# A change to a kernel

A Trainium2 kernel in raw Bass. Each change is traced through the code before it is run; then its result is given, and at the end why.

## The inputs

From the reference program:

~~~python
kernel_name = 'mk_conv_preact_d4_conv_nhwc32_r2_df3bb2'
~~~

The reference program's inputs, by name, type and shape:

~~~text
x: float32 [32, 32, 32, 32]
L0_conv_weight: float32 [1, 32, 32, 32, 32, 9]
L0_conv_bias_p: float32 [1, 32, 32, 32]
L0_conv_gamma: float32 [32]
L0_conv_beta: float32 [32]
L1_conv_weights: float32 [32, 32, 32, 32, 3, 3]
L2_conv_weight: float32 [1, 32, 32, 32, 32, 9]
L2_conv_bias_p: float32 [1, 32, 32, 32]
L2_conv_gamma: float32 [32]
L2_conv_beta: float32 [32]
L3_conv_weight: float32 [32, 32, 560, 32]
L3_conv_idx_a: int32 [496]
L3_conv_idx_b: int32 [496]
~~~

## The kernel

This version passes the check below. Parts that the changes do not touch are left out, as marked.

~~~python
from contextlib import ExitStack
import concourse.bass as bass
from concourse import mybir
F32 = mybir.dt.float32
F16 = mybir.dt.float16
BF16 = mybir.dt.bfloat16
I32 = mybir.dt.int32
ALU = mybir.AluOpType
ACT = mybir.ActivationFunctionType
X = mybir.AxisListType.X
P = 128
B = C = H = W = 32
G = 4
V = 32 // G
TAPS = 3
STATE = V * W * B
BLOCK = W * B
BLOCKS = 8
PIECES = 4
COLS = W // PIECES
CHUNKS = BLOCKS * PIECES
KINDS = 3
REACH = TAPS * C
CHUNK = KINDS * COLS * REACH
PIECE = COLS * B
ABS_DVE = 2048
SLOTS = 8
FIRST_SLOT = (0, 0, 4)
FRONT = 8
XSLOTS = 4
GN_COUNT = C * H * 2
BN_COUNT = B * H * W
GN_EPS = 1e-5
BN_EPS = 1e-5
HALF_SCALE = 1024.0
MASKS = 2
PAIRS = W * (W - 1) // 2
FEATS = 2 * W + PAIRS
PT = 4
TILED = PT * P
SQUARES = TILED - PAIRS
C4 = 4
NK = V * C // C4
POS = G * C4
FCOL = POS * B
PART = C * B
KPART = C // C4
GROUP = 4
NGROUP = NK // GROUP
WSLOTS = 4
WSTEP = PT * POS * W
HALF = GROUP // 2
GT = GROUP * PT
GCOLS = GROUP * C4 * B
OWN = HALF * C4 * W
ASLOTS = 2
BSLOTS = 4
FSLOTS = 8
LSLOTS = 3
TILES = NK * PT
def build(nc, x, w_conv, bias, gamma_beta, w_pairs, w_own, mats, sel_rows, sel_index, out):
    ctx = ExitStack()
    with ctx:
        def sb(name, shape, dt):
            return ctx.enter_context(nc.sbuf_tensor(name, shape, dt))
        def sem(name):
            return ctx.enter_context(nc.semaphore(name))
        def sems(name, n):
            return [sem(f"{name}{i}") for i in range(n)]
        state_a = sb("state_a", [P, STATE + BLOCK], F32)
        state_b = sb("state_b", [P, STATE + BLOCK], F32)
# ... lines 72 to 75 left out
        nothing = sb("nothing", [P, PIECE], F32)[:, :]
# ... lines 77 to 79 left out
        mats_sb = sb("mats_sb", [P, 5, P], F32)
        same_half, everywhere, same_channel, same_pair, identity = (mats_sb[:, n, :] for n in range(5))
        stats = sb("stats", [P, 6, 512], F32)
        red = stats[:, 0:2, :]
        mean, rstd, tmp_a, tmp_b = (stats[:, n, :] for n in range(2, 6))
        MB = BLOCKS * B
        sums = stats[:, 0:2, :].rearrange("p s n -> p (s n)")
        sums_sq = state_a[:, STATE:STATE + BLOCK]
        abs_sums = sb("abs_sums", [P, 2 * CHUNKS], F32)
        row_sums = sb("row_sums", [P, BLOCKS * W], F32)
        square_sums = sb("square_sums", [P, 2 * BLOCKS], F32)
        abs_sum = sb("abs_sum", [P, 1], F32)
        sc = sb("sc", [P, 32], F32)
# ... lines 93 to 98 left out
        sq_row = as_f32[:, 3 * CHUNK // 2:3 * CHUNK // 2 + BLOCK].rearrange("p (h n) -> p h n", h=2)
# ... lines 100 to 102 left out
        first = SLOTS // 2 * CHUNK
# ... lines 104 to 106 left out
        first = 4 * OWN + 2 * GCOLS
# ... lines 108 to 113 left out
        BESIDE = (FSLOTS + LSLOTS) * FCOL
        xn = state_b[:, BESIDE:BESIDE + 2 * PART].rearrange("p (s n) -> p s n", s=2)
        psum = ctx.enter_context(nc.psum_tensor("psum", [P, 8, 512], F32))
        x_in = sems("x_in", BLOCKS)
        consts_in = sem("consts_in")
        mats_in = sem("mats_in")
# ... lines 120 to 131 left out
        centred = sem("centred")
        xn_made = sem("xn_made")
        hi_made = sem("hi_made")
        front_made = sem("front_made")
        norm_made = sems("norm_made", 3)
        squares = sems("squares", 4)
        gn_red = sems("gn_red", 4)
        gn_acc = sems("gn_acc", 4)
        gn_sums = sems("gn_sums", 4)
        gn_ready = sems("gn_ready", 4)
        row_squared = sem("row_squared")
        row_summed = sem("row_summed")
        state_done = sems("state_done", 3)
# ... lines 145 to 152 left out
        masks_made = sems("masks_made", 2)
        masked = sems("masked", 2)
# ... lines 155 to 158 left out
        dve_chain = sem("dve_chain")
# ... lines 160 to 179 left out
        def blk(t, m):
            return t[:, m * BLOCK:(m + 1) * BLOCK]
        def rows_of(t, e):
            return t[:, e * 512:(e + 1) * 512]
        def normed(layer, m, j):
            aux = states[layer][1]
            first = (m + 1) * BLOCK + j * PIECE
            return aux[:, first:first + PIECE]
        def at(e):
            return (e % 2, e // 2) if e < FRONT else divmod(e, PIECES)
        def order(m, j):
            return 2 * j + m if m < 2 else PIECES * m + j
        def needed(n):
            m, j = divmod(n, PIECES)
            return order(min(m + 1, BLOCKS - 1), j)
        def slot(layer, n):
            return (n + FIRST_SLOT[layer]) % (PIECES if layer == 1 else SLOTS)
        def loads(layer, n):
            if layer == 0:
                return n // SLOTS + 1
            if layer == 1:
                return CHUNKS // SLOTS + n // PIECES + 1
            early = CHUNKS // SLOTS + (CHUNKS // PIECES if slot(2, n) < PIECES else 0)
            return early + n // SLOTS + 1
        def wait_normed(eng, layer, e):
            if layer == 1 and e < FRONT:
                eng.wait_ge(front_made, FRONT + e + 1)
            else:
                eng.wait_ge(norm_made[layer], e + 1 - (FRONT if layer == 1 else 0))
        def normalise(eng, layer, e):
            m, j = at(e)
            st = states[layer][0]
            old = st[:, m * BLOCK + j * PIECE:m * BLOCK + (j + 1) * PIECE]
            new = normed(layer, m, j) if layer == 1 else xn_ring[:, e % XSLOTS, :]
            if layer < 2:
                old, new = (t.rearrange("p (s b) -> p s b", b=B) for t in (old, new))
                m_op, r_op = (t[:, m * B:(m + 1) * B].unsqueeze(1).to_broadcast([P, COLS, B]) for t in (mean, rstd))
            else:
                old, new = (t.rearrange("p (q t b) -> p q t b", t=2, b=B) for t in (old, new))
                m_op, r_op = (t[:, j * PIECE // 2:(j + 1) * PIECE // 2].rearrange("p (q b) -> p q b", b=B)
                              .unsqueeze(2).to_broadcast([P, COLS // 2, 2, B]) for t in (mean, rstd))
            return (lambda: eng.tensor_tensor(new, old, m_op, ALU.subtract)), (lambda: eng.tensor_tensor(new, new, r_op, ALU.mult))
        def halves(layer, e):
            m, j = at(e)
            return normed(layer, m, j).bitcast(F16).rearrange("p (k n) -> p k n", k=2)
        @block.sync
        def _(sp):
            def load_weights(layer, n):
                s = slot(layer, n)
                sp.dma_start(wring[:, s, :], w_conv[layer][n]).then_inc(w_in[s], 16)
            def load_pairs(k):
                sp.dma_start(wpairs[:, k % WSLOTS, :], w_pairs[k]).then_inc(pairs_in[k % WSLOTS], 16)
            def load_own(grp, half):
                sp.dma_start(own_w[:, half, :, :], w_own[grp, half]).then_inc(own_in[half], 16)
            def signed(n):
                sp.wait_ge(signs_made, n + 1)
                sp.wait_ge(abs_made, n + 1)
            for m in range(BLOCKS):
                sp.dma_start(blk(state_a, m), blk(x, m)).then_inc(x_in[m], 16)
            sp.dma_start(mats_sb[:, :, :], mats).then_inc(mats_in, 16)
            for n in range(CHUNKS):
                if n >= SLOTS:
                    signed(n - SLOTS)
# ... lines 243 to 298 left out
        def _(pool):
            for dst, src in [(sel_i, sel_index), (row_id[:, :], sel_rows), (gb_sb[:, :], gamma_beta),
                             (bias_sb[0][:, :], bias[0]), (bias_sb[1][:, :], bias[1])]:
                pool.dma_start(dst, src).then_inc(consts_in, 16)
            pool.memset(nothing, 0.0).then_inc(nothing_set, 1)
            centre = [0]
            def xn_of(layer, e, made):
                if layer != 1:
                    pool.wait_ge(norm_made[layer], e - XSLOTS + 1)
                sub, mul = normalise(pool, layer, e)
                sub().then_inc(centred, 1)
                centre[0] += 1
                pool.wait_ge(centred, centre[0])
                mul().then_inc(made, 1)
            def low_half(layer, e):
                pool.wait_ge(hi_made, CHUNKS * (layer // 2) + e + 1)
                hv = halves(layer, e)
                pool.tensor_tensor(hv[:, 1, :], xn_ring[:, e % XSLOTS, :], hv[:, 0, :], ALU.subtract).then_inc(norm_made[layer], 1)
            def copy_near(layer, n):
                m, j = divmod(n, PIECES)
                wait_normed(pool, layer, order(m, j))
                if n >= PIECES:
                    pool.wait_ge(conv_done, CHUNKS * layer + n - PIECES + 1)
                dst, src = near[:, j, :], normed(layer, m, j)
                if layer != 1:
                    dst, src = dst.bitcast(F16), src.bitcast(F16)
                pool.tensor_copy(dst, src).then_inc(near_made, 1)
            for layer in range(3):
                pool.wait_ge(gn_ready[layer], 1)
                ready = 0
                for n in range(CHUNKS):
                    upto = min(CHUNKS, needed(n) + 3)
                    for e in range(ready, upto):
                        if e >= FRONT:
                            xn_of(layer, e, norm_made[1] if layer == 1 else xn_made)
                        if layer != 1 and e:
                            low_half(layer, e - 1)
                        if layer != 1 and e == CHUNKS - 1:
# ... lines 337 to 339 left out
            def copy_ring(k):
                if k % (2 * GROUP) == 0:
                    pool.wait_ge(parts_in[k // GROUP // 2], 16 * 4 * G)
                if k >= GROUP:
                    pool.wait_ge(gathered, (k - GROUP + 1) * PT)
                pool.tensor_copy(ring[:, k % GROUP, :].rearrange("p (g n) -> p g n", g=G),
                                 parts[:, k // KPART % 2, :, k % KPART * C4 * B:(k % KPART + 1) * C4 * B]).then_inc(ring_made, 1)
            def copy_own(grp):
                pool.wait_ge(part_made, grp // 2 + 1)
                if grp:
                    pool.wait_ge(own_used, 2 * grp)
                pool.tensor_copy(own_x, xn[:, grp // 2 % 2, grp % 2 * GCOLS:(grp % 2 + 1) * GCOLS]).then_inc(own_copied, 1)
            m_op, r_op = (t[:, 0:B].unsqueeze(1).to_broadcast([P, C, B]) for t in (mean, rstd))
            def normalise_part(i):
                if i >= 2:
                    pool.wait_ge(squared, 2 * (i - 1))
                    pool.wait_ge(hi_split, i - 1)
                    pool.wait_ge(lo_split, i - 1)
                    pool.wait_ge(own_copied, 2 * (i - 1))
                dst, src = (t.rearrange("p (c b) -> p c b", b=B) for t in (xn[:, i % 2, :], state_a[:, i * PART:(i + 1) * PART]))
                pool.tensor_tensor(dst, src, m_op, ALU.subtract).then_inc(part_centred, 1)
                pool.wait_ge(part_centred, i)
                pool.tensor_tensor(dst, dst, r_op, ALU.mult).then_inc(part_made, 1)
# ... lines 363 to 372 left out
        CONSTS = 16 * 5
        @block.scalar
        def _(act):
            def take_root(out, inv, nth):
                act.wait_ge(inverse, nth)
                act.activation(out, inv, ACT.Sqrt).then_inc(root, 1)
            def square(layer):
                st, aux = states[layer]
                for m in range(BLOCKS):
                    if layer == 0:
                        act.wait_ge(x_in[m], 16)
                    else:
                        act.wait_ge(state_done[0], m + 1)
                    act.activation(blk(aux, m), blk(st, m), ACT.Square).then_inc(squares[layer], 1)
            def sign_of(layer, n):
                done = CHUNKS * (layer // 2) + n
                act.wait_ge(w_in[slot(layer, n)], 16 * loads(layer, n))
                if done:
                    act.wait_ge(signs_made, done)
                act.activation(unused[:, :], wring[:, slot(layer, n), ABS_DVE:], ACT.Abs, accum_out=abs_sums[:, CHUNKS + n:CHUNKS + n + 1])
                act.activation(signs[:, n % PIECES, :], wring[:, slot(layer, n), :], ACT.Sign).then_inc(signs_made, 1)
            def high_half(layer, e):
                if e < FRONT:
                    act.wait_ge(front_made, FRONT * layer + e + 1)
                else:
                    act.wait_ge(xn_made, (CHUNKS - FRONT) * (layer // 2) + e - FRONT + 1)
                act.activation(halves(layer, e)[:, 0, :], xn_ring[:, e % XSLOTS, :], ACT.Copy).then_inc(hi_made, 1)
            def load_beyond(layer, n):
                m, j = divmod(n, PIECES)
                wait_normed(act, layer, needed(n))
                for quad, other in ((0, m + 1), (G - 1, m - 1)):
                    q = slice(quad * C, (quad + 1) * C)
                    src = normed(layer, other, j)[q, :] if 0 <= other < BLOCKS else nothing[q, :]
                    act.dma_start(beyond[q, j, :], src).then_inc(beyond_in[j], 16)
            def used(layer, n):
                if n >= PIECES:
                    act.wait_ge(conv_done, CHUNKS * layer + n - PIECES + 1)
            def square_half(layer, e):
                m = layer // 2
                if e or m:
                    act.wait_ge(rows_squared, 2 * BLOCKS * m + e)
                act.wait_ge(bank_free[e % 2], 1 + BLOCKS * layer + e // 2 + 1)
                act.activation(sq_out, rows_of(states[layer][1], e), ACT.Square,
                               accum_out=square_sums[:, e:e + 1]).then_inc(rows_squared, 1)
            def square_row(e):
                act.wait_ge(bank_free[e % 2], 1 + BLOCKS + e // 2 + 1)
                if e >= 2:
                    act.wait_ge(row_summed, e - 1)
                act.activation(sq_row[:, e % 2, :], rows_of(state_b, e), ACT.Square).then_inc(row_squared, 1)
            act.wait_ge(nothing_set, 1)
            for layer in range(3):
# ... lines 424 to 429 left out
                if layer == 2:
                    act.wait_ge(conv_done, CHUNKS * 2)
                    act.wait_ge(row_summed, 2 * BLOCKS)
                if layer != 1:
                    for n in range(2):
                        sign_of(layer, n)
                width = MB if layer < 2 else 512
                take_root(rstd[:, 0:width], tmp_a[:, 0:width], (1, 3, 4)[layer])
                if layer == 1:
                    for n in range(CHUNKS):
                        m, j = divmod(n, PIECES)
# ... lines 441 to 444 left out
                                       [:, 2 * j:2 * j + 2, PIECES * m:PIECES * (m + 1), :], ACT.Copy).then_inc(rest_made, 1)
                        if n > PIECES and j in (1, 2):
                            square_row(2 * (m - 1) + j - 1)
                    for e in range(2 * BLOCKS - 2, 2 * BLOCKS):
                        square_row(e)
                    continue
                m2 = layer // 2
                ready = 0
                for n in range(CHUNKS):
                    upto = min(CHUNKS, needed(n) + 3)
                    for e in range(ready, upto):
                        high_half(layer, e)
                    ready = max(ready, upto)
                    used(layer, n)
                    load_beyond(layer, n)
# ... lines 460 to 462 left out
                        square_half(layer, 2 * (n // PIECES - 1) + n % PIECES - 1)
                for e in range(2 * BLOCKS - 2, 2 * BLOCKS):
                    square_half(layer, e)
                take_root(sc[:, 11:12], sc[:, 15:16], (2, 0, 5)[layer])
                for m in range(BLOCKS):
                    act.wait_ge(bn_affine[m2], m + 1)
                    act.activation(blk(scratch, m), blk(scratch, m), ACT.Relu,
                                   accum_out=relu_sums[:, m:m + 1]).then_inc(relu_made[m2], 1)
                for m in range(MASKS, BLOCKS):
                    act.wait_ge(relu_made[m2], m + 1)
                    act.activation(blk(scratch, m), blk(scratch, m), ACT.Sign).then_inc(masks_made[m2], 1)
            for i in range(V):
                act.wait_ge(transposed, i + 1)
                act.activation(blk(state_b, i), blk(state_a, i), ACT.Square).then_inc(squares[3], 1)
            take_root(rstd[:, 0:B], tmp_a[:, 0:B], 6)
            def high(i):
                act.wait_ge(part_made, i + 1)
                if i >= 2:
                    act.wait_ge(parts_in[i - 2], 16 * 4 * G)
                act.activation(hi_lo[:, i % 2, 0, :], xn[:, i % 2, :], ACT.Copy, scale=HALF_SCALE).then_inc(hi_split, 1)
            def square_own(grp):
                act.wait_ge(part_made, grp // 2 + 1)
                if grp:
                    act.wait_ge(own_used, 2 * grp)
                act.activation(own_xsq, xn[:, grp // 2 % 2, grp % 2 * GCOLS:(grp % 2 + 1) * GCOLS],
                               ACT.Square).then_inc(squared, 1)
# ... lines 489 to 503 left out
        def _(dve):
            chain = [0]
            def link(ins):
                chain[0] += 1
                ins.then_inc(dve_chain, 1)
                dve.wait_ge(dve_chain, chain[0])
            def inverse_root(out, var, tmp, eps, nth):
                link(dve.tensor_scalar(var, var, eps, None, ALU.add))
                dve.reciprocal(tmp, var).then_inc(inverse, 1)
                dve.wait_ge(root, nth)
                link(dve.tensor_tensor(tmp, out, out, ALU.mult))
                link(dve.tensor_tensor(tmp, tmp, var, ALU.mult))
                link(dve.tensor_scalar(tmp, tmp, -0.5, 1.5, ALU.mult, ALU.add))
                link(dve.tensor_tensor(out, out, tmp, ALU.mult))
            dve.memset(sc[:, :], 0.0).then_inc(bank_free[0], 1)
            dve.memset(abs_sums[:, :], 0.0).then_inc(sums_cleared, 1)
            dve.memset(row_sums[:, 0:1], 0.0).then_inc(bank_free[1], 1)
            dve.memset(row_sums[:, 1:2], 0.0).then_inc(result_made, 2)
            dve.wait_ge(consts_in, CONSTS)
            dve.tensor_scalar(sel[:, :], sel_i, row_id[:, 0:1], None, ALU.is_equal).then_inc(sel_made, 1)
            def sum_rows(side, src, m, layer):
                dve.tensor_reduce(red[:, side, m * B:(m + 1) * B], blk(src, m).rearrange("p (h b) -> p b h", b=B), X,
                                  ALU.add).then_inc(gn_red[layer], 1)
            for layer in range(3):
                st, scratch = states[layer]
                if layer < 2:
                    for m in range(BLOCKS + 1):
                        if layer == 0 and m < BLOCKS:
                            dve.wait_ge(x_in[m], 16)
                            sum_rows(0, st, m, 0)
                        if m:
                            dve.wait_ge(squares[layer], m)
                            sum_rows(1, scratch, m - 1, layer)
                dve.wait_ge(gn_sums[layer], 1)
                width = MB if layer < 2 else 512
                total, total_sq = psum[:, 4, 0:width], psum[:, 5, 0:width]
                mn, rs, ta, tb = (t[:, 0:width] for t in (mean, rstd, tmp_a, tmp_b))
                link(dve.tensor_scalar(mn, total, 1.0 / GN_COUNT, None, ALU.mult))
                link(dve.tensor_tensor(ta, mn, mn, ALU.mult))
                link(dve.scalar_tensor_tensor(tb, total_sq, 1.0 / GN_COUNT, ta, ALU.mult, ALU.subtract))
                inverse_root(rs, tb, ta, GN_EPS, (1, 3, 4)[layer])
                dve.tensor_scalar(rs, rs, 1.0 if layer == 1 else HALF_SCALE, None, ALU.mult).then_inc(gn_ready[layer], 1)
                dve.wait_ge(gn_ready[layer], 1)
                for e in range(FRONT):
                    if layer != 1 and e >= XSLOTS:
                        dve.wait_ge(norm_made[layer], e - XSLOTS + 1)
                    sub, mul = normalise(dve, layer, e)
                    link(sub())
                    mul().then_inc(front_made, 1)
                if layer == 1:
                    link(dve.memset(sums, 0.0))
                    link(dve.memset(sums_sq, 0.0))
                    for e in range(2 * BLOCKS):
                        m, h = divmod(e, 2)
                        cols = slice(h * 512, (h + 1) * 512)
                        dve.wait_ge(conv_done, CHUNKS + PIECES * m + 3 + h)
                        dve.transpose(rows_of(scratch, e).rearrange("p (w b) -> p w b", b=B),
                                      psum[:, h, :].rearrange("p (w o) -> p w o", o=C)).then_inc(bank_free[h], 1)
                        dve.wait_ge(bank_free[h], 1 + BLOCKS + m + 1)
                        link(dve.tensor_tensor(sums[:, cols], sums[:, cols], rows_of(scratch, e), ALU.add))
                        dve.wait_ge(row_squared, e + 1)
                        dve.tensor_tensor(sums_sq[:, cols], sums_sq[:, cols], sq_row[:, h, :], ALU.add).then_inc(row_summed, 1)
                        dve.wait_ge(row_summed, e + 1)
                    continue
                m2 = layer // 2
# ... lines 569 to 572 left out
                def evacuate(e):
                    m, h = divmod(e, 2)
                    raw = rows_of(scratch, e).rearrange("p (w b) -> p w b", b=B)
                    dve.wait_ge(conv_done, CHUNKS * layer + PIECES * m + 3 + h)
                    dve.transpose(raw, psum[:, h, :].rearrange("p (w o) -> p w o", o=C)).then_inc(bank_free[h], 1)
                    dve.wait_ge(bank_free[h], 1 + BLOCKS * layer + m + 1)
                    dve.tensor_reduce(row_sums[:, e * 16:(e + 1) * 16], raw, X, ALU.add).then_inc(rows_summed, 1)
# ... lines 580 to 605 left out
                dve.scalar_tensor_tensor(sc[:, 3:4], sc[:, 24:25], sc[:, 0:1], sc[:, 23:24], ALU.mult,
                                         ALU.add).then_inc(bn_sums_in[m2], 1)
                dve.wait_ge(bn_sums[m2], 1)
                link(dve.tensor_scalar(sc[:, 6:8], psum[:, 4, 8:10], 1.0 / BN_COUNT, None, ALU.mult))
                link(dve.tensor_tensor(sc[:, 8:9], sc[:, 6:7], sc[:, 6:7], ALU.mult))
                link(dve.tensor_tensor(sc[:, 10:11], sc[:, 7:8], sc[:, 8:9], ALU.subtract))
                inverse_root(sc[:, 11:12], sc[:, 10:11], sc[:, 15:16], BN_EPS, 2 + 3 * m2)
                link(dve.tensor_tensor(sc[:, 4:5], sc[:, 11:12], gb_sb[:, 2 * m2:2 * m2 + 1], ALU.mult))
                link(dve.tensor_tensor(sc[:, 12:13], sc[:, 4:5], sc[:, 6:7], ALU.mult))
                link(dve.tensor_tensor(sc[:, 5:6], gb_sb[:, 2 * m2 + 1:2 * m2 + 2], sc[:, 12:13], ALU.subtract))
# ... lines 616 to 625 left out
                dve.wait_ge(relu_made[m2], BLOCKS)
                dve.tensor_reduce(sc[:, 13:14], relu_sums[:, :], X, ALU.add).then_inc(relu_red[m2], 1)
                dve.wait_ge(relu_total[m2], 1)
                link(dve.tensor_scalar(sc[:, 14:15], psum[:, 4, 24:25], 1.0 / (BN_COUNT * C), None, ALU.mult))
                for m in range(BLOCKS):
                    if m < MASKS:
                        dve.wait_ge(masked[m2], m + 1)
                    else:
                        dve.wait_ge(masks_made[m2], m - MASKS + 1)
                    dve.scalar_tensor_tensor(blk(st, m), blk(scratch, m), sc[:, 14:15], blk(st, m),
                                             ALU.mult, ALU.add).then_inc(state_done[layer], 1)
# ... lines 637 to 648 left out
            link(dve.tensor_scalar(mn, red[:, 0, 0:B], 1.0 / GN_COUNT, None, ALU.mult))
            link(dve.tensor_tensor(ta, mn, mn, ALU.mult))
            link(dve.scalar_tensor_tensor(tb, psum[:, 5, 0:B], 1.0 / GN_COUNT, ta, ALU.mult, ALU.subtract))
            inverse_root(rs, tb, ta, GN_EPS, 6)
            m_op, r_op = (t.unsqueeze(1).to_broadcast([P, C, B]) for t in (mn, rs))
            first, old = (t.rearrange("p (c b) -> p c b", b=B) for t in (xn[:, 0, :], state_a[:, 0:PART]))
            link(dve.tensor_tensor(first, old, m_op, ALU.subtract))
            dve.tensor_tensor(first, first, r_op, ALU.mult).then_inc(part_made, 1)
            def low(i):
                dve.wait_ge(part_made, i + 1)
                dve.wait_ge(hi_split, i + 1)
                dve.scalar_tensor_tensor(hi_lo[:, i % 2, 1, :], xn[:, i % 2, :], HALF_SCALE, hi_lo[:, i % 2, 0, :],
                                         ALU.mult, ALU.subtract).then_inc(lo_split, 1)
            def add_result(half):
                dve.wait_ge(mixed, (half + 1) * HALF * PT)
                cols = slice(half * HALF * C4 * B, (half + 1) * HALF * C4 * B)
                dve.tensor_tensor(state_a[:, cols], psum[:, 6 + half % 2, 0:HALF * C4 * B], state_a[:, cols], ALU.add
                                  ).then_inc(result_made, 1)
# ... lines 667 to 681 left out
        def _(pe):
            def conv(layer, it, j, started):
                binary = layer != 1
                pe.wait_ge(near_made, it * PIECES + (CHUNKS * layer + j + 1))
                pe.wait_ge(beyond_in[j], it * 32 + (32 * BLOCKS * layer + 32))
                if j < 2:
                    pe.wait_ge(bank_free[j], it + (BLOCKS * layer + 1))
                if binary:
                    pe.wait_ge(signs_made, it * PIECES + (CHUNKS * (layer // 2) + j + 1))
                    weights, here, there = signs, near.bitcast(F16), beyond.bitcast(F16)
                    here, there = (t.rearrange("p j (k s b) -> p j s k b", k=2, b=B) for t in (here, there))
                else:
                    pe.wait_ge(w_in[j], it * 16 + 16 * loads(1, j))
                    pe.wait_ge(rest_made, it * PIECES + (j + 1))
                    weights, here, there = wring, near, beyond
                    here, there = (t.rearrange("p j (s k b) -> p j s k b", k=1, b=B) for t in (here, there))
                pe.sem_inc(piece_begun, 1)
                weights = weights.rearrange("p n (l s r) -> p n l s r", l=KINDS, s=COLS)
                pairs = [(2, 0, 2, here), (0, 0, 2, here), (1, 2, 2, here), (2, 2, 2, here)]
                singles = [(0, 3, 1, there), (0, 2, 1, here), (1, 1, 1, here), (1, 0, 1, there)]
                for tiles in (pairs, singles):
                    for s in range(COLS):
                        col = j * COLS + s
                        lo, hi = max(col - 1, 0), min(col + 2, W)
                        spans = [(a, b) for a, b in ((lo, min(hi, W // 2)), (max(lo, W // 2), hi)) if a < b]
                        for k in range(2 if binary else 1):
                            for a, b in spans:
                                bank = a // (W // 2)
                                for g, (kind, quad, count, acts) in enumerate(tiles):
                                    q = slice(quad * C, (quad + count) * C)
                                    last = pe.matmul(psum[g * B:(g + 1) * B, bank, (a * C) % 512:(a * C) % 512 + (b - a) * C],
                                                     acts[q, j, s, k, :],
                                                     weights[q, j, kind, s, (a - col + 1) * C:(b - col + 1) * C],
                                                     start=(bank, g) not in started, stop=False, skip_group_check=True)
                                    started.add((bank, g))
                if not binary:
                    views = rest.rearrange("p j (q h b) -> p j q h b", q=2, b=B)
                    for q in range(2):
                        for g in range(G):
                            col = (2 * j + q) * P
                            last = pe.matmul(psum[g * B:(g + 1) * B, col // 512, col % 512:col % 512 + P], views[:, j, q, g, :],
                                             identity, start=False, stop=False, skip_group_check=True)
                last.then_inc(conv_done, 1)
            pe.wait_ge(mats_in, 16)
            for layer in range(3):
                if layer == 0:
                    pe.wait_ge(gn_red[0], 2 * BLOCKS)
                    pe.matmul(psum[:, 4, 0:MB], same_half, red[:, 0, 0:MB], start=True, stop=True)
                if layer == 1:
                    by_h = state_a[:, 0:STATE].rearrange("p (m h b) -> p h m b", m=BLOCKS, b=B)
                    for part in range(2):
                        ms = slice(part * BLOCKS // 2, (part + 1) * BLOCKS // 2)
                        pe.wait_ge(state_done[0], ms.stop)
                        for h in range(H):
                            pe.matmul(psum[:, 4, ms.start * B:ms.stop * B], same_half, by_h[:, h, ms, :],
                                      start=(part == 0 and h == 0), stop=(h == H - 1), skip_group_check=True)
                    pe.wait_ge(gn_red[1], BLOCKS)
                if layer < 2:
                    last = pe.matmul(psum[:, 5, 0:MB], same_half, red[:, 1, 0:MB], start=True, stop=True)
                else:
                    pe.wait_ge(row_summed, 2 * BLOCKS)
                    for side, total in enumerate((sums, sums_sq)):
                        by_t = total.rearrange("p (q t b) -> p q t b", t=2, b=B)
                        for t in range(2):
                            last = pe.matmul(psum[:, 4 + side, :], everywhere, by_t[:, :, t, :], start=(t == 0), stop=(t == 1))
                last.then_inc(gn_sums[layer], 1)
                with pe.Fori(0, BLOCKS) as it:
                    started = set()
                    for j in range(PIECES):
                        conv(layer, it, j, started)
                if layer == 1:
                    continue
                m = layer // 2
# ... lines 755 to 769 left out
            def gather(j, t):
                if t % PT == 0:
                    pe.wait_ge(ring_made, j * GROUP + (t // PT + 1))
                for side in range(2):
                    half = slice(side * 2 * W, (side + 1) * 2 * W)
                    bank = (0, ASLOTS)[side] + t % (ASLOTS, BSLOTS)[side]
                    last = pe.matmul(psum[:, bank, :], sel[half, t % PT * P:(t % PT + 1) * P],
                                     ring[half, t // PT, :], start=True, stop=True)
                last.then_inc(gathered, 1)
            def own_terms(half):
                for k in range(2):
                    for c in range(HALF * C4):
                        n = half * HALF * C4 + c
                        for g in range(G):
                            q = slice(g * W, (g + 1) * W)
                            last = pe.matmul(psum[q, 6 + half, c * B:(c + 1) * B], own_w[q, half, k, c * W:(c + 1) * W],
                                             (own_x, own_xsq)[k][q, n * B:(n + 1) * B],
                                             start=(k == 0 and c == 0), stop=False, skip_group_check=True)
                last.then_inc(own_used, 1)
# ... lines 789 to 841 left out
def _rearranged(np, inputs):
# ... lines 843 to 850 left out
    gb = np.stack([np.tile(inputs[n], G) for n in
# ... lines 852 to 859 left out
    mats = np.stack([p[:, None] // (2 * C) == p // (2 * C), np.ones((P, P), bool), p[:, None] % C == p % C,
                     p[:, None] % C // 2 == p % C // 2, p[:, None] == p], axis=1).astype(np.float32)
    own = np.arange(SQUARES, dtype=np.int32)
    sides = [np.concatenate([inputs[n].astype(np.int32), own]) for n in ("L3_conv_idx_a", "L3_conv_idx_b")]
    index = np.repeat(np.stack(sides), 2 * W, axis=0)
# ... lines 865 to 867 left out
def kernel(**inputs):
# ... lines 869 to 874 left out
    a = {k: nc.dram_tensor(f"in_{k}", v.shape, mybir.dt.from_np(v.dtype), kind="ExternalInput").ap()
         for k, v in arrays.items()}
    out = nc.dram_tensor("out_0", (P, STATE), F32, kind="ExternalOutput").ap()
# ... lines 878 to 883 left out
~~~

## The check

Each version is built for the chip and then run in the instruction-level simulator with its race detector on. The run must end, and the outputs must be finite and agree with the reference within bounds. A version can fail by a data race, a semaphore race, a deadlock, NaN or inf, wrong values, a read of memory that it has not written, or a refusal by the build. The simulator fills memory that was never written with NaN and refuses most reads of bytes that still belong to an earlier tile. The race detector takes semaphore waits and drains, with what follows from them, as order. Queue order serves between TensorE's matmuls and transposes, except in the row-tile case below; on another engine it does not order a compute instruction's write after an earlier compute instruction's read, whatever the distance. It also counts as data races, when nothing orders them, two engines on one PSUM bank and 32-partition quadrant, reads included; two matmuls from different row tiles of one tiling mode into one bank and quadrant; and two Pool instructions in which different Q7 cores both read or both write the same 16 partitions, the cores being counted from each operand's start partition. A wait on an engine's compute instruction covers its earlier compute instructions. Most reads of SBUF or PSUM bytes last written under another tensor's name are refused, padding included.

## Change 1, to the kernel above

~~~diff
--- before.py
+++ after.py
@@ -23,10 +23,11 @@
 REACH = TAPS * C
 CHUNK = KINDS * COLS * REACH
 PIECE = COLS * B
-ABS_DVE = 2048
+ABS_DVE = 1792
 SLOTS = 8
 FIRST_SLOT = (0, 0, 4)
 FRONT = 8
+STAT_GROUPS = (((0, 2), (2, 8)), ((0, 2), (2, 4), (4, 8)), ((0, 8),))
 XSLOTS = 4
 GN_COUNT = C * H * 2
 BN_COUNT = B * H * W
@@ -83,6 +84,7 @@
         red = stats[:, 0:2, :]
         mean, rstd, tmp_a, tmp_b = (stats[:, n, :] for n in range(2, 6))
         MB = BLOCKS * B
+        red_t = [stats[:, n, MB:2 * MB] for n in (2, 3)]
         sums = stats[:, 0:2, :].rearrange("p s n -> p (s n)")
         sums_sq = state_a[:, STATE:STATE + BLOCK]
         abs_sums = sb("abs_sums", [P, 2 * CHUNKS], F32)
@@ -132,7 +134,6 @@
         centred = sem("centred")
         xn_made = sem("xn_made")
         hi_made = sem("hi_made")
-        front_made = sem("front_made")
         norm_made = sems("norm_made", 3)
         squares = sems("squares", 4)
         gn_red = sems("gn_red", 4)
@@ -202,10 +203,9 @@
             early = CHUNKS // SLOTS + (CHUNKS // PIECES if slot(2, n) < PIECES else 0)
             return early + n // SLOTS + 1
         def wait_normed(eng, layer, e):
-            if layer == 1 and e < FRONT:
-                eng.wait_ge(front_made, FRONT + e + 1)
-            else:
-                eng.wait_ge(norm_made[layer], e + 1 - (FRONT if layer == 1 else 0))
+            eng.wait_ge(norm_made[layer], e + 1)
+        def group_of(layer, m):
+            return [first <= m < end for first, end in STAT_GROUPS[layer]].index(True)
         def normalise(eng, layer, e):
             m, j = at(e)
             st = states[layer][0]
@@ -236,7 +236,8 @@
                 sp.wait_ge(abs_made, n + 1)
             for m in range(BLOCKS):
                 sp.dma_start(blk(state_a, m), blk(x, m)).then_inc(x_in[m], 16)
-            sp.dma_start(mats_sb[:, :, :], mats).then_inc(mats_in, 16)
+                if m == 1:
+                    sp.dma_start(mats_sb[:, :, :], mats).then_inc(mats_in, 16)
             for n in range(CHUNKS):
                 if n >= SLOTS:
                     signed(n - SLOTS)
@@ -303,7 +304,8 @@
             pool.memset(nothing, 0.0).then_inc(nothing_set, 1)
             centre = [0]
             def xn_of(layer, e, made):
-                if layer != 1:
+                pool.wait_ge(gn_ready[layer], group_of(layer, at(e)[0]) + 1)
+                if layer != 1 and e >= XSLOTS:
                     pool.wait_ge(norm_made[layer], e - XSLOTS + 1)
                 sub, mul = normalise(pool, layer, e)
                 sub().then_inc(centred, 1)
@@ -324,13 +326,11 @@
                     dst, src = dst.bitcast(F16), src.bitcast(F16)
                 pool.tensor_copy(dst, src).then_inc(near_made, 1)
             for layer in range(3):
-                pool.wait_ge(gn_ready[layer], 1)
                 ready = 0
                 for n in range(CHUNKS):
                     upto = min(CHUNKS, needed(n) + 3)
                     for e in range(ready, upto):
-                        if e >= FRONT:
-                            xn_of(layer, e, norm_made[1] if layer == 1 else xn_made)
+                        xn_of(layer, e, norm_made[1] if layer == 1 else xn_made)
                         if layer != 1 and e:
                             low_half(layer, e - 1)
                         if layer != 1 and e == CHUNKS - 1:
@@ -376,14 +376,22 @@
             def take_root(out, inv, nth):
                 act.wait_ge(inverse, nth)
                 act.activation(out, inv, ACT.Sqrt).then_inc(root, 1)
+            def gn_root(layer, group):
+                first, end = STAT_GROUPS[layer][group]
+                cols = slice(first * B, end * B) if layer < 2 else slice(0, 512)
+                take_root(rstd[:, cols], tmp_a[:, cols], ((1, 2), (4, 5, 6), (7,))[layer][group])
             def square(layer):
                 st, aux = states[layer]
                 for m in range(BLOCKS):
                     if layer == 0:
                         act.wait_ge(x_in[m], 16)
                     else:
-                        act.wait_ge(state_done[0], m + 1)
-                    act.activation(blk(aux, m), blk(st, m), ACT.Square).then_inc(squares[layer], 1)
+                        act.wait_ge(state_done[0], min(m + 2, BLOCKS))
+                    act.activation(blk(aux, m + 1), blk(st, m), ACT.Square).then_inc(squares[layer], 1)
+                    if (layer, m) in ((0, BLOCKS - 1), (1, 1)):
+                        gn_root(layer, 0)
+                    if (layer, m) == (1, BLOCKS - 1):
+                        gn_root(1, 1)
             def sign_of(layer, n):
                 done = CHUNKS * (layer // 2) + n
                 act.wait_ge(w_in[slot(layer, n)], 16 * loads(layer, n))
@@ -392,10 +400,7 @@
                 act.activation(unused[:, :], wring[:, slot(layer, n), ABS_DVE:], ACT.Abs, accum_out=abs_sums[:, CHUNKS + n:CHUNKS + n + 1])
                 act.activation(signs[:, n % PIECES, :], wring[:, slot(layer, n), :], ACT.Sign).then_inc(signs_made, 1)
             def high_half(layer, e):
-                if e < FRONT:
-                    act.wait_ge(front_made, FRONT * layer + e + 1)
-                else:
-                    act.wait_ge(xn_made, (CHUNKS - FRONT) * (layer // 2) + e - FRONT + 1)
+                act.wait_ge(xn_made, CHUNKS * (layer // 2) + e + 1)
                 act.activation(halves(layer, e)[:, 0, :], xn_ring[:, e % XSLOTS, :], ACT.Copy).then_inc(hi_made, 1)
             def load_beyond(layer, n):
                 m, j = divmod(n, PIECES)
@@ -433,8 +438,8 @@
                 if layer != 1:
                     for n in range(2):
                         sign_of(layer, n)
-                width = MB if layer < 2 else 512
-                take_root(rstd[:, 0:width], tmp_a[:, 0:width], (1, 3, 4)[layer])
+                if layer == 2:
+                    gn_root(2, 0)
                 if layer == 1:
                     for n in range(CHUNKS):
                         m, j = divmod(n, PIECES)
@@ -445,6 +450,8 @@
                                        [:, 2 * j:2 * j + 2, PIECES * m:PIECES * (m + 1), :], ACT.Copy).then_inc(rest_made, 1)
                         if n > PIECES and j in (1, 2):
                             square_row(2 * (m - 1) + j - 1)
+                        if n == 10:
+                            gn_root(1, 2)
                     for e in range(2 * BLOCKS - 2, 2 * BLOCKS):
                         square_row(e)
                     continue
@@ -453,6 +460,8 @@
                 for n in range(CHUNKS):
                     upto = min(CHUNKS, needed(n) + 3)
                     for e in range(ready, upto):
+                        if layer == 0 and e == FRONT:
+                            gn_root(0, 1)
                         high_half(layer, e)
                     ready = max(ready, upto)
                     used(layer, n)
@@ -463,7 +472,7 @@
                         square_half(layer, 2 * (n // PIECES - 1) + n % PIECES - 1)
                 for e in range(2 * BLOCKS - 2, 2 * BLOCKS):
                     square_half(layer, e)
-                take_root(sc[:, 11:12], sc[:, 15:16], (2, 0, 5)[layer])
+                take_root(sc[:, 11:12], sc[:, 15:16], (3, 0, 8)[layer])
                 for m in range(BLOCKS):
                     act.wait_ge(bn_affine[m2], m + 1)
                     act.activation(blk(scratch, m), blk(scratch, m), ACT.Relu,
@@ -474,7 +483,7 @@
             for i in range(V):
                 act.wait_ge(transposed, i + 1)
                 act.activation(blk(state_b, i), blk(state_a, i), ACT.Square).then_inc(squares[3], 1)
-            take_root(rstd[:, 0:B], tmp_a[:, 0:B], 6)
+            take_root(rstd[:, 0:B], tmp_a[:, 0:B], 9)
             def high(i):
                 act.wait_ge(part_made, i + 1)
                 if i >= 2:
@@ -507,14 +516,14 @@
                 chain[0] += 1
                 ins.then_inc(dve_chain, 1)
                 dve.wait_ge(dve_chain, chain[0])
-            def inverse_root(out, var, tmp, eps, nth):
+            def inverse_root(out, var, tmp, eps, nth, scale=1.0):
                 link(dve.tensor_scalar(var, var, eps, None, ALU.add))
                 dve.reciprocal(tmp, var).then_inc(inverse, 1)
                 dve.wait_ge(root, nth)
                 link(dve.tensor_tensor(tmp, out, out, ALU.mult))
                 link(dve.tensor_tensor(tmp, tmp, var, ALU.mult))
-                link(dve.tensor_scalar(tmp, tmp, -0.5, 1.5, ALU.mult, ALU.add))
-                link(dve.tensor_tensor(out, out, tmp, ALU.mult))
+                link(dve.tensor_scalar(tmp, tmp, -0.5 * scale, 1.5 * scale, ALU.mult, ALU.add))
+                return dve.tensor_tensor(out, out, tmp, ALU.mult)
             dve.memset(sc[:, :], 0.0).then_inc(bank_free[0], 1)
             dve.memset(abs_sums[:, :], 0.0).then_inc(sums_cleared, 1)
             dve.memset(row_sums[:, 0:1], 0.0).then_inc(bank_free[1], 1)
@@ -522,47 +531,73 @@
             dve.wait_ge(consts_in, CONSTS)
             dve.tensor_scalar(sel[:, :], sel_i, row_id[:, 0:1], None, ALU.is_equal).then_inc(sel_made, 1)
             def sum_rows(side, src, m, layer):
-                dve.tensor_reduce(red[:, side, m * B:(m + 1) * B], blk(src, m).rearrange("p (h b) -> p b h", b=B), X,
+                dve.tensor_reduce(red_t[side][:, m * B:(m + 1) * B], src.rearrange("p (h b) -> p b h", b=B), X,
                                   ALU.add).then_inc(gn_red[layer], 1)
             for layer in range(3):
                 st, scratch = states[layer]
-                if layer < 2:
-                    for m in range(BLOCKS + 1):
-                        if layer == 0 and m < BLOCKS:
+                def add_state(ms):
+                    for m in ms:
+                        if m < MASKS:
+                            dve.wait_ge(masked[0], m + 1)
+                        else:
+                            dve.wait_ge(masks_made[0], m - MASKS + 1)
+                        dve.scalar_tensor_tensor(blk(state_a, m), blk(state_b, m), sc[:, 14:15], blk(state_a, m),
+                                                 ALU.mult, ALU.add).then_inc(state_done[0], 1)
+                def sum_group(layer, ms):
+                    for m in ms:
+                        if layer == 0:
                             dve.wait_ge(x_in[m], 16)
-                            sum_rows(0, st, m, 0)
-                        if m:
-                            dve.wait_ge(squares[layer], m)
-                            sum_rows(1, scratch, m - 1, layer)
-                dve.wait_ge(gn_sums[layer], 1)
-                width = MB if layer < 2 else 512
-                total, total_sq = psum[:, 4, 0:width], psum[:, 5, 0:width]
-                mn, rs, ta, tb = (t[:, 0:width] for t in (mean, rstd, tmp_a, tmp_b))
-                link(dve.tensor_scalar(mn, total, 1.0 / GN_COUNT, None, ALU.mult))
-                link(dve.tensor_tensor(ta, mn, mn, ALU.mult))
-                link(dve.scalar_tensor_tensor(tb, total_sq, 1.0 / GN_COUNT, ta, ALU.mult, ALU.subtract))
-                inverse_root(rs, tb, ta, GN_EPS, (1, 3, 4)[layer])
-                dve.tensor_scalar(rs, rs, 1.0 if layer == 1 else HALF_SCALE, None, ALU.mult).then_inc(gn_ready[layer], 1)
-                dve.wait_ge(gn_ready[layer], 1)
-                for e in range(FRONT):
-                    if layer != 1 and e >= XSLOTS:
-                        dve.wait_ge(norm_made[layer], e - XSLOTS + 1)
-                    sub, mul = normalise(dve, layer, e)
-                    link(sub())
-                    mul().then_inc(front_made, 1)
+                        else:
+                            dve.wait_ge(state_done[0], m + 1)
+                        if layer or m < 2:
+                            sum_rows(0, blk(state_a, m), m, layer)
+                        dve.wait_ge(squares[layer], m + 1)
+                        sum_rows(1, blk(state_b, m + 1), m, layer)
+                def finish_group(layer, group):
+                    first, end = STAT_GROUPS[layer][group]
+                    dve.wait_ge(gn_sums[layer], group + 1)
+                    cols = slice(first * B, end * B) if layer < 2 else slice(0, 512)
+                    total, total_sq = (psum[:, 4 + group % 2 * 2 + n, cols] for n in range(2))
+                    mn, rs, ta, tb = (t[:, cols] for t in (mean, rstd, tmp_a, tmp_b))
+                    link(dve.tensor_scalar(mn, total, 1.0 / GN_COUNT, None, ALU.mult))
+                    link(dve.tensor_tensor(ta, mn, mn, ALU.mult))
+                    link(dve.scalar_tensor_tensor(tb, total_sq, 1.0 / GN_COUNT, ta, ALU.mult, ALU.subtract))
+                    inverse_root(rs, tb, ta, GN_EPS, ((1, 2), (4, 5, 6), (7,))[layer][group],
+                                 1.0 if layer == 1 else HALF_SCALE).then_inc(gn_ready[layer], 1)
+                if layer == 0:
+                    sum_group(0, range(0, 2))
+                    finish_group(0, 0)
+                    sum_group(0, range(2, BLOCKS))
+                    finish_group(0, 1)
+                elif layer == 1:
+                    add_state(range(0, 3))
+                    sum_group(1, range(0, 2))
+                    finish_group(1, 0)
+                    add_state(range(3, BLOCKS))
+                    sum_group(1, range(2, 4))
+                    finish_group(1, 1)
+                else:
+                    finish_group(2, 0)
                 if layer == 1:
-                    link(dve.memset(sums, 0.0))
-                    link(dve.memset(sums_sq, 0.0))
                     for e in range(2 * BLOCKS):
                         m, h = divmod(e, 2)
+                        if e == 0:
+                            sum_group(1, range(4, BLOCKS))
+                        if e == 4:
+                            finish_group(1, 2)
                         cols = slice(h * 512, (h + 1) * 512)
                         dve.wait_ge(conv_done, CHUNKS + PIECES * m + 3 + h)
                         dve.transpose(rows_of(scratch, e).rearrange("p (w b) -> p w b", b=B),
                                       psum[:, h, :].rearrange("p (w o) -> p w o", o=C)).then_inc(bank_free[h], 1)
                         dve.wait_ge(bank_free[h], 1 + BLOCKS + m + 1)
-                        link(dve.tensor_tensor(sums[:, cols], sums[:, cols], rows_of(scratch, e), ALU.add))
-                        dve.wait_ge(row_squared, e + 1)
-                        dve.tensor_tensor(sums_sq[:, cols], sums_sq[:, cols], sq_row[:, h, :], ALU.add).then_inc(row_summed, 1)
+                        if m == 0:
+                            link(dve.tensor_copy(sums[:, cols], rows_of(scratch, e)))
+                            dve.wait_ge(row_squared, e + 1)
+                            dve.tensor_copy(sums_sq[:, cols], sq_row[:, h, :]).then_inc(row_summed, 1)
+                        else:
+                            link(dve.tensor_tensor(sums[:, cols], sums[:, cols], rows_of(scratch, e), ALU.add))
+                            dve.wait_ge(row_squared, e + 1)
+                            dve.tensor_tensor(sums_sq[:, cols], sums_sq[:, cols], sq_row[:, h, :], ALU.add).then_inc(row_summed, 1)
                         dve.wait_ge(row_summed, e + 1)
                     continue
                 m2 = layer // 2
@@ -609,7 +644,7 @@
                 link(dve.tensor_scalar(sc[:, 6:8], psum[:, 4, 8:10], 1.0 / BN_COUNT, None, ALU.mult))
                 link(dve.tensor_tensor(sc[:, 8:9], sc[:, 6:7], sc[:, 6:7], ALU.mult))
                 link(dve.tensor_tensor(sc[:, 10:11], sc[:, 7:8], sc[:, 8:9], ALU.subtract))
-                inverse_root(sc[:, 11:12], sc[:, 10:11], sc[:, 15:16], BN_EPS, 2 + 3 * m2)
+                link(inverse_root(sc[:, 11:12], sc[:, 10:11], sc[:, 15:16], BN_EPS, 3 + 5 * m2))
                 link(dve.tensor_tensor(sc[:, 4:5], sc[:, 11:12], gb_sb[:, 2 * m2:2 * m2 + 1], ALU.mult))
                 link(dve.tensor_tensor(sc[:, 12:13], sc[:, 4:5], sc[:, 6:7], ALU.mult))
                 link(dve.tensor_tensor(sc[:, 5:6], gb_sb[:, 2 * m2 + 1:2 * m2 + 2], sc[:, 12:13], ALU.subtract))
@@ -628,6 +663,8 @@
                 dve.wait_ge(relu_total[m2], 1)
                 link(dve.tensor_scalar(sc[:, 14:15], psum[:, 4, 24:25], 1.0 / (BN_COUNT * C), None, ALU.mult))
                 for m in range(BLOCKS):
+                    if layer == 0:
+                        break
                     if m < MASKS:
                         dve.wait_ge(masked[m2], m + 1)
                     else:
@@ -649,7 +686,7 @@
             link(dve.tensor_scalar(mn, red[:, 0, 0:B], 1.0 / GN_COUNT, None, ALU.mult))
             link(dve.tensor_tensor(ta, mn, mn, ALU.mult))
             link(dve.scalar_tensor_tensor(tb, psum[:, 5, 0:B], 1.0 / GN_COUNT, ta, ALU.mult, ALU.subtract))
-            inverse_root(rs, tb, ta, GN_EPS, 6)
+            link(inverse_root(rs, tb, ta, GN_EPS, 9))
             m_op, r_op = (t.unsqueeze(1).to_broadcast([P, C, B]) for t in (mn, rs))
             first, old = (t.rearrange("p (c b) -> p c b", b=B) for t in (xn[:, 0, :], state_a[:, 0:PART]))
             link(dve.tensor_tensor(first, old, m_op, ALU.subtract))
@@ -722,33 +759,43 @@
                             last = pe.matmul(psum[g * B:(g + 1) * B, col // 512, col % 512:col % 512 + P], views[:, j, q, g, :],
                                              identity, start=False, stop=False, skip_group_check=True)
                 last.then_inc(conv_done, 1)
+            def sum_over(layer, group):
+                first, end = STAT_GROUPS[layer][group]
+                cols = slice(first * B, end * B)
+                by_h = state_a[:, 0:STATE].rearrange("p (m h b) -> p h m b", m=BLOCKS, b=B)
+                if layer == 0 and group:
+                    for m in range(first, end):
+                        pe.wait_ge(x_in[m], 16)
+                    for h in range(H):
+                        pe.matmul(psum[:, 4 + group % 2 * 2, cols], same_half, by_h[:, h, first:end, :], start=(h == 0), stop=(h == H - 1))
+                pe.wait_ge(gn_red[layer], BLOCKS + 2 if layer == 0 and group else 2 * end)
+                if layer or not group:
+                    pe.matmul(psum[:, 4 + group % 2 * 2, cols], same_half, red_t[0][:, cols], start=True, stop=True)
+                pe.matmul(psum[:, 5 + group % 2 * 2, cols], same_half, red_t[1][:, cols], start=True, stop=True).then_inc(gn_sums[layer], 1)
             pe.wait_ge(mats_in, 16)
             for layer in range(3):
-                if layer == 0:
-                    pe.wait_ge(gn_red[0], 2 * BLOCKS)
-                    pe.matmul(psum[:, 4, 0:MB], same_half, red[:, 0, 0:MB], start=True, stop=True)
-                if layer == 1:
-                    by_h = state_a[:, 0:STATE].rearrange("p (m h b) -> p h m b", m=BLOCKS, b=B)
-                    for part in range(2):
-                        ms = slice(part * BLOCKS // 2, (part + 1) * BLOCKS // 2)
-                        pe.wait_ge(state_done[0], ms.stop)
-                        for h in range(H):
-                            pe.matmul(psum[:, 4, ms.start * B:ms.stop * B], same_half, by_h[:, h, ms, :],
-                                      start=(part == 0 and h == 0), stop=(h == H - 1), skip_group_check=True)
-                    pe.wait_ge(gn_red[1], BLOCKS)
                 if layer < 2:
-                    last = pe.matmul(psum[:, 5, 0:MB], same_half, red[:, 1, 0:MB], start=True, stop=True)
+                    for group, (first, end) in enumerate(STAT_GROUPS[layer]):
+                        if layer == 1 and group == 2:
+                            break
+                        sum_over(layer, group)
                 else:
                     pe.wait_ge(row_summed, 2 * BLOCKS)
                     for side, total in enumerate((sums, sums_sq)):
                         by_t = total.rearrange("p (q t b) -> p q t b", t=2, b=B)
                         for t in range(2):
                             last = pe.matmul(psum[:, 4 + side, :], everywhere, by_t[:, :, t, :], start=(t == 0), stop=(t == 1))
-                last.then_inc(gn_sums[layer], 1)
-                with pe.Fori(0, BLOCKS) as it:
-                    started = set()
-                    for j in range(PIECES):
-                        conv(layer, it, j, started)
+                    last.then_inc(gn_sums[layer], 1)
+                done = 2 if layer == 1 else 0
+                for first, end in ((0, done), (done, BLOCKS)):
+                    if first == end:
+                        continue
+                    with pe.Fori(first, end) as it:
+                        started = set()
+                        for j in range(PIECES):
+                            conv(layer, it, j, started)
+                    if layer == 1 and end == done:
+                        sum_over(1, 2)
                 if layer == 1:
                     continue
                 m = layer // 2
~~~

### Trace

1. Hunks in order.
- `ABS_DVE` 2048→1792; `STAT_GROUPS` added; `red_t` added (stats rows 2 and 3, columns 256:512).
- `front_made` gone; `wait_normed` is uniform; `group_of` added.
- SP: the `mats` load moves after x block 1.
- Pool: `xn_of` makes every e, waiting on `gn_ready` per group.
- ACT: `gn_root`; squares go to `blk(aux, m + 1)`; `xn_made` is counted from 0; roots renumbered.
- DVE: scale folded into `inverse_root`; `add_state`, `sum_group`, `finish_group`; memsets of `sums` become copies at m=0; the layer 0 state update moves.
- PE: `sum_over` on banks 4/5 or 6/7; the layer 1 Fori is split at 2.

2. ABS_DVE. CHUNK = 3·8·96 = 2304, so the ACT share is 512 columns instead of 256. The allocation of `unused` and the DVE share are left out; growth is at most about 1 KiB. Nothing printed conflicts.

3. `red_t` against live statistics. In layers 0 and 1 `cols` ends at 8·32 = 256, so mean and rstd use 0:256 and `red_t` uses 256:512. Disjoint. Layer 2 writes all 512 columns, but after `gn_sums[2]`, which PE raises after its last read of `red_t` in `sum_over(1, 2)`. Closed. Every column that PE reads from `red_t[0]` must have been written. Layer 0 group 0 reads 0:64, written by `if layer or m < 2`. Layer 0 group 1 uses `by_h` from state_a instead. Layer 1 writes all m.

4. gn_red counts. Layer 0: blocks 0 and 1 give 4 = 2·end; blocks 2..7 add 6, total 10 = `BLOCKS + 2`. Layer 1: 4, 8, 16 = 2·end for ends 2, 4, 8. `by_h` for group 1 waits on x_in[2..7] first; its output is 192 columns and its operand [128, 6, 32], with start only at h=0. All agree.

5. Shifted squares. Does block m+1 of state_b hold something live? Layer 0: blocks 1..8, inside STATE+BLOCK. `normed(0, m, j)` is also in block m+1; group 0 overwrites blocks 1 and 2 only after gn_ready 1, which follows both reductions. Squares in blocks 3..8 survive until group 1 is ready. In layer 1, block m+1 still holds the masks that `add_state` reads. `state_done[0], min(m + 2, BLOCKS)` gives: m=0 waits 2, m=1 waits 3, m=6 waits 8, m=7 waits 8 and writes block 8. Each write follows the mask read. DVE runs `add_state(range(0,3))` before it needs squares 2, so no cycle arises.

6. Root numbering. DVE increments `inverse` in the order layer 0: 1, 2; BN 3; layer 1: 4, 5, 6; layer 2: 7; BN `3 + 5 * m2` = 8; last 9. The ACT tuples are the same, in the same order. The roots have different columns per group. The folded scale gives out·(1.5−0.5·out²·var)·scale, equal to the old product. The returned instruction is linked in the BN and final uses, and increments gn_ready in `finish_group`; no following DVE instruction reads rs, and group columns are disjoint.

7. Layer 0 deadlock check. ACT does all eight squares, then root 1; DVE waits for it, then reduces blocks 2..7. ACT goes on: uptos are 4, 6, 8 for n=0..2, and 10 for n=3. At e=8 it takes root 2. Before that, load_beyond(0,2) needs norm_made 6; Pool at n=2 makes xn up to e=7 and low halves up to 6, all from group 0. DVE reaches inverse 2 once PE has done `sum_over(0, 1)`, which waits on no conv. Pool's e=8 waits for gn_ready 2 only at n=3. If a left-out sign line waits for an early conv, PE can do it: pieces 0..3 use only blocks 0 and 1. No cycle.

8. xn_ring. e=4 waits norm_made 1, low_half(0) complete, which itself waited for hi_made. xn_made is 32·(layer//2)+e+1, matching Pool's every-e increment. For layer 2, e<4 has no ring wait, but gn_ready[2] follows all layer 0 readers through layer 1's sums. Closed.

9. Layer 1 start. DVE: add 0..2, sum 0..1, finish 0 (inverse 4; ACT root at m=1), add 3..7, sum 2..3, finish 1 (ACT root at m=7). PE supplies both sums before conv. Pool writes blocks 1 and 2 of state_b while DVE reads masks in 3..7: disjoint. ACT's rest copies may read all state_a blocks; ACT has already waited for state_done 8 in `square`.

10. Layer 1, third group. The first Fori runs it=0,1, n≤7; needed(7) = order(2,3) = 11, upto 14, so e≤13, block 3: group 1. DVE at e=0 reduces blocks 4..7 first (gn_red 16), so PE passes its wait after conv block 1. DVE evacuates e=0..3; e=3 needs row_squared 4, from `square_row(2 * (2 - 1) + 2 - 1)` at n=10, just ahead of `gn_root(1, 2)`. Can ACT reach n=10? load_beyond needs order(3,2) = 14, norm_made 15; Pool makes e=14 (block 3) at n=8, upto 15. Pool first wants group 2 at e=16, n=10, after that. `used(1, 10)` wants conv_done 32+7, inside the first Fori. DVE at e=4 then finds gn_sums 3 and issues inverse 6. This is the tightest spot, and it closes.

11. Fori(2, 8). Waits use absolute `it`: near_made it·4+…, bank_free it+9. At it=2 that is 11 = 1+8+2, the evacuation of block 1. `started` is fresh, so start clears each bank and column group once per block, as before.

12. PSUM banks. Layer 1 group 2 reuses banks 4 and 5: DVE's reads for group 0 precede its reductions, which gn_red 16 covers. Groups 1 use 6 and 7 while DVE reads 4 and 5. In layer 2 PE writes 4 and 5 after row_summed 16, after finish_group(1, 2). TensorE pairs have queue order, the row-tile case apart.

13. `sums` at m=0 is copied for both halves, all 1024 columns, before any add; `sums_sq` likewise, after row_squared. Link and row_summed order the next access. The evacuation of layer 1 writes state_b block m, while squares 5..8 were read at e=0 and normed blocks of m−1 were finished by conv_done. No overlap.

14. Weighing. No fault follows from the printed lines. The riskiest new access is the square written over mask block m+1, closed by `act.wait_ge(state_done[0], min(m + 2, BLOCKS))`; the riskiest wait is root 6 at n=10, closed by Pool's e=14 needing only group 1. Residual risk is in the left-out uses of `unused` and `ABS_DVE`. A pass is forecast.

Verdict before the run: it passes the check (chance of passing: 83 in 100).

### Result

The version passed the check. It also gave the right result on a Trainium2 chip.

## Why change 1 passed

A near version failed with a data race:

~~~text
PsumBankConflict: PSUM bank conflict (core 0): DVE READ(psum) and the earlier PE WRITE(psum) both use PSUM bank 4, partitions 0-31, and nothing orders them: the earlier instruction is PE instruction #11 and engine DVE is only synchronized with PE instructions through #2.
Prior Instruction I-5328 :  PE Matmult out=[dt.float32@psum_set+2112:[[4096, 128], [1, 192]]] in=[dt.float32@state_a_set+2304:[[9216, 128], [1024, 6], [1, 32]], dt.float32@mats_sb_set:[[640, 128], [1, 128]]] start_tensor_calc=False stop_tensor_calc=False tile_size=(128, 128) tile_position=(0, 0) 
[cut]
~~~

From that version to this one:

~~~diff
--- before.py
+++ after.py
@@ -558,5 +558,5 @@
                     dve.wait_ge(gn_sums[layer], group + 1)
                     cols = slice(first * B, end * B) if layer < 2 else slice(0, 512)
-                    total, total_sq = psum[:, 4, cols], psum[:, 5, cols]
+                    total, total_sq = (psum[:, 4 + group % 2 * 2 + n, cols] for n in range(2))
                     mn, rs, ta, tb = (t[:, cols] for t in (mean, rstd, tmp_a, tmp_b))
                     link(dve.tensor_scalar(mn, total, 1.0 / GN_COUNT, None, ALU.mult))
@@ -768,9 +768,9 @@
                         pe.wait_ge(x_in[m], 16)
                     for h in range(H):
-                        pe.matmul(psum[:, 4, cols], same_half, by_h[:, h, first:end, :], start=(h == 0), stop=(h == H - 1))
+                        pe.matmul(psum[:, 4 + group % 2 * 2, cols], same_half, by_h[:, h, first:end, :], start=(h == 0), stop=(h == H - 1))
                 pe.wait_ge(gn_red[layer], BLOCKS + 2 if layer == 0 and group else 2 * end)
                 if layer or not group:
-                    pe.matmul(psum[:, 4, cols], same_half, red_t[0][:, cols], start=True, stop=True)
-                pe.matmul(psum[:, 5, cols], same_half, red_t[1][:, cols], start=True, stop=True).then_inc(gn_sums[layer], 1)
+                    pe.matmul(psum[:, 4 + group % 2 * 2, cols], same_half, red_t[0][:, cols], start=True, stop=True)
+                pe.matmul(psum[:, 5 + group % 2 * 2, cols], same_half, red_t[1][:, cols], start=True, stop=True).then_inc(gn_sums[layer], 1)
             pe.wait_ge(mats_in, 16)
             for layer in range(3):
~~~

The weak spot is layer 0's second statistics group. In `sum_over(0, 1)` PE waits only on `x_in[2]` to `x_in[7]` before its 32 `by_h` matmuls. Its `gn_red` wait for 10 comes after them, so nothing orders these writes after DVE's reads of group 0's totals in `finish_group(0, 0)`.

The line that keeps it right is `psum[:, 4 + group % 2 * 2, cols]`, with the same choice in `total, total_sq`. Group 0 uses banks 4 and 5, group 1 uses 6 and 7.

The near version had `psum[:, 4, cols]` for both. Its message shows that write: offset 2112 is bank 4, column 64, 192 columns wide, from `state_a`, with DVE synchronized only through PE #2. That is likely group 0's last matmul, which raises `gn_sums`. The DVE read is likely of group 0's columns 0:64. Disjoint columns do not help: the Trainium skill's PSUM page makes the hazard one of bank and 32-partition quadrant, and on the chip a collision raises an error and can return wrong data.

Layer 1's group 2 returns to banks 4 and 5, but there both matmuls follow `gn_red` 16. DVE reaches that only after group 0's reads, and a wait on an engine's compute instruction covers its earlier compute instructions.

The trace in hindsight. The forecast was right. Step 12 decided it: "Groups 1 use 6 and 7 while DVE reads 4 and 5". With step 4's note that `by_h` for group 1 waits on `x_in` first, it closes the race that the near version shows, though step 14 ranked other places as riskiest. Steps 2 and 14 left `unused` and the DVE share of `ABS_DVE` open, and step 7 guessed about a left-out sign line; the pass settles these for the check. Steps 5 and 9 take the place of the layer 1 `square` call from left-out lines.

To carry over. When a reduction is split into groups and one group's matmuls wait only on input loads, check that their PSUM bank differs from the one another engine may still be reading for the earlier group; disjoint columns of one bank do not suffice.
